# A change to a kernel

A Trainium2 kernel in raw Bass. Each change is traced through the code before it is run; then its result is given, and at the end why.

## The inputs

From the reference program:

~~~python
kernel_name = 'mk_seq_postln_d1_jaxref_r4_b46bf4'
~~~

The reference program's inputs, by name, type and shape:

~~~text
L0_attn_x: float32 [2, 2048, 256]
L0_attn_w_qkv: float32 [768, 256]
L0_attn_w_o: float32 [256, 256]
L0_attn_ln1_g: float32 [256]
L0_attn_ln1_b: float32 [256]
L0_attn_ln2_g: float32 [256]
L0_attn_ln2_b: float32 [256]
L0_attn_mlp_w1: float32 [1024, 256]
L0_attn_mlp_b1: float32 [1024]
L0_attn_mlp_w2: float32 [256, 1024]
L0_attn_mlp_b2: float32 [256]
L0_ffn_wqkv: float32 [2, 256, 1536]
L0_ffn_q_scale: float32 [2, 64]
L0_ffn_k_scale: float32 [2, 64]
L0_ffn_wo: float32 [2, 512, 256]
L0_ffn_ln_g: float32 [2, 256]
L0_ffn_ln_b: float32 [2, 256]
L0_ffn_w1: float32 [2, 256, 1364]
L0_ffn_b1: float32 [2, 1364]
L0_ffn_w2: float32 [2, 682, 256]
L0_ffn_b2: float32 [2, 256]
~~~

## The kernel

This version passes the check below. Parts that the changes do not touch are left out, as marked.

~~~python
from contextlib import ExitStack
import concourse.bass as bass
import numpy as np
from concourse import mybir
F32 = mybir.dt.float32
F32R = mybir.dt.float32r
I32 = mybir.dt.int32
ALU = mybir.AluOpType
ACT = mybir.ActivationFunctionType
AX = mybir.AxisListType
P = 128
B, SEQ, D = 2, 2048, 256
TOK = B * SEQ
NCH = TOK // P
U = 4
ITERS = NCH // U
KD = D // P
# ... lines 18 to 22 left out
SPLIT = 8
VRING = 4
MASKED = -1.0e30
BIG = 3.0e38
class Attention:
    def __init__(self, heads, dim, rows, row_step):
        self.NH, self.DH = heads, dim
# ... lines 30 to 35 left out
        self.KO = self.OC // P
        self.QKV = 3 * self.OC
        self.WCOLS = KD * self.QKV + self.KO * D
# ... lines 39 to 45 stand in the diff
        self.H, self.gated = hidden, gated
        self.TURNS, self.Y = turns, turns[2:6]
        self.Z, self.FIRST_Z = z_banks, first_z_banks
        self.EARLY = early
        self.NF = -(-hidden // P)
        self.rows = [min(P, hidden - P * f) for f in range(self.NF)]
# ... lines 52 to 55 left out
        self.WCOLS = KD * self.IN + self.NF * D
MLP_A = Mlp(4 * D, False, (0, 4, 5, 6, 7, 3), (1, 2), (0, 1), 4)
# ... lines 58 to 64 stand in the diff
    return n % (NCH // B) == 0
def a_keys(n):
    before, now = (n - 1) % 3, n % 3
    lo, hi = min(before, now), max(before, now)
    return slice(lo, hi + 1, hi - lo), (0 if now == lo else 1)
# ... lines 70 to 76 stand in the diff
def b_batch_first(n):
    return n % (NCH // B) == 0
# ... lines 79 to 84 left out
def build(nc, io):
# ... lines 86 to 90 left out
    with ctx:
        def sbuf(name, shape, dt=F32, at=ctx):
            return at.enter_context(nc.sbuf_tensor(name, shape, dt))
        def sem(name):
            return ctx.enter_context(nc.semaphore(name))
        psum = ctx.enter_context(nc.psum_tensor("psum", [P, 8, 512], F32))
        bank = [psum[:, i, :] for i in range(8)]
        work = bank[0:3]
        scores = bank[3:5]
        probs_t = bank[5:7]
        heads_out = bank[7]
        w_raw = sbuf("w_raw", [P, max(WA, WM)])
        wa_hi, wa_lo = sbuf("wa_hi", [P, WA], F32R), sbuf("wa_lo", [P, WA], F32R)
        wm_hi, wm_lo = sbuf("wm_hi", [P, WM], F32R), sbuf("wm_lo", [P, WM], F32R)
        ident = sbuf("ident", [P, P])
# ... lines 106 to 123 left out
        y_out = sbuf("y_out", [P, 2, D])
        x_in = sbuf("x_in", [P, U, 2, P])
        x_res = sbuf("x_res", [P, 2, D])
        b_h_hi, b_h_lo = sbuf("b_h_hi", [P, 2, D], F32R), sbuf("b_h_lo", [P, 2, D], F32R)
        h_hi, h_lo = b_h_hi[:, 0, :], b_h_lo[:, 0, :]
        a_o_hi, a_o_lo = b_h_hi[:, 1, :], b_h_lo[:, 1, :]
# ... lines 130 to 133 left out
        head_t, a_o = rope_in[:, 2:4, :].rearrange("p a d -> p (a d)"), mask[:]
# ... lines 135 to 156 left out
        a_ctx = ExitStack()
        z = sbuf("z", [P, D], at=a_ctx)
        h32 = sbuf("h32", [P, D], at=a_ctx)
        stats = sbuf("stats", [P, 6], at=a_ctx)
# ... lines 161 to 170 stand in the diff
        p_now, p_before = [sbuf(n, [P, 4, 4, P], at=a_ctx) for n in ("p_now", "p_before")]
        not_yet = sbuf("not_yet", [P, P], at=a_ctx)
        big = sbuf("big", [P, 1], at=a_ctx)
        wm_raw = sbuf("wm_raw", [P, MLP_A.WCOLS], at=a_ctx)
# ... lines 175 to 193 left out
        wa_loaded, wm_loaded = sem("wa_loaded"), sem("wm_loaded")
        wa_split, wm_split = sem("wa_split"), sem("wm_split")
        wa_hi_done, wm_hi_done = sem("wa_hi_done"), sem("wm_hi_done")
        def sems(prefix, names):
# ... lines 198 to 204 stand in the diff
            xt_ready h_hi h_lo projected v_copied q_squared k_squared norm2_part norm2_ready rnorm_ready
            rope_ready q_parts k_parts q_rot k_rot qk_t kt_hi qt_hi kt_copied qt_copied
# ... lines 207 to 211 left out
        MA = sems("ma", " ".join(n for n in mlp_names.split() if n not in ("hid_ready", "u_lo_pool", "out_store")))
# ... lines 213 to 225 left out
        def sp_attention_a(sp):
            S = SA
            def load(n):
                sp.dma_start(x_in[:, n % U, :, :].rearrange("p a d -> p (a d)"),
                             io["x"][n * P:n * P + P, :]).then_inc(S[f"load{n % U}"], 16)
            def load_residual(n):
                sp.dma_start(x_res[:, n % 2, :], io["x"][n * P:n * P + P, :]).then_inc(S[f"res{n % 2}"], 16)
            def store(n):
                sp.wait_ge(S["y_ready"], n + 1)
                sp.dma_start(x_mid[n * P:n * P + P, :], y_out[:, n % 2, :]).then_inc(S[f"store{n % 2}"], 16)
            load(0)
            sp.dma_start(ident[:], io["ident"]).then_inc(consts_loaded, 16)
            sp.dma_start(vec_a[:], io["vec_a"]).then_inc(consts_loaded, 16)
# ... lines 239 to 244 stand in the diff
            sp.wait_ge(consts_set, 1)
            sp.dma_start(x_mid_sh[0:1, :], zero_row[0:1, 0, :]).then_inc(first_zero_stored, 16)
# ... lines 247 to 263 left out
        def sp_attention(sp, layer, opening=False):
# ... lines 265 to 312 left out
        def sp_mlp(sp, c, S, layer, opening=False):
# ... lines 314 to 395 left out
        def _(sp):
# ... lines 397 to 399 left out
            sp.sem_inc(MA["store"], 32)
# ... lines 401 to 404 left out
            sp_mlp(sp, MLP_A, MA, None)
            for layer in range(LAYERS):
# ... lines 407 to 412 stand in the diff
            return nc.tensor.matmul(out, a_lo, b_hi, start=False, stop=last)
        def pe_attention_a(pe):
            c, S = ATT_A, SA
            W0, W1, W2, O = bank[0], bank[1], bank[2], bank[3]
# ... lines 417 to 419 left out
            wo_lo = wa_lo[:, KD * c.QKV:c.WCOLS].rearrange("p (k n) -> p k n", k=c.KO)
            def transpose_z(m):
# ... lines 422 to 431 stand in the diff
                    mm = product3(out[:, 0:w], h_hi[:, k * P:k * P + P], h_lo[:, k * P:k * P + P],
                                  wqkv_hi[:, k, c0:c0 + w], wqkv_lo[:, k, c0:c0 + w], k == 0, k == KD - 1)
                return mm
            def project_qk(n):
                if n == 0:
                    pe.wait_ge(wa_split, SPLIT)
# ... lines 438 to 574 stand in the diff
            transpose_o(NCH - 1)
            pe_mlp(pe, MLP_A, MA, None, opening=3)
            out_project(NCH - 1)
            pe.wait_ge(S["y_ready"], NCH)
        def pe_attention(pe, layer, opening=False):
            c, S, g0 = ATT_B, SB, layer * NCH
            W0, W1, W2, O = bank[0], bank[2], bank[1], bank[3]
# ... lines 582 to 587 left out
            def transpose_x(n):
# ... lines 589 to 598 left out
                src = x_in[:, n % U, :, :].rearrange("p a d -> p (a d)")
# ... lines 600 to 667 left out
            def transpose_probs(n, r):
                i = 2 * (g0 + n) + r
                pe.wait_ge(S["exp_ready"], i + 1)
                if n == NCH - 1 and r == 1:
                    pe.wait_ge(S["y_ready"], g0 + NCH - 2)
                now = a_keys(n)[1]
                for k in range(4):
                    for half in (now,) if b_batch_first(n) else (0, 1):
                        at = (k % 2) * 256 + half * P
                        mm = nc.tensor.transpose(bank[4 + 2 * r + k // 2][:, at:at + P], b_probs[:, r, k, half, :], ident[:])
                mm.then_inc(S["pt_ready"], 1)
# ... lines 679 to 780 left out
        def hidden_bank(c, f, part=0):
# ... lines 782 to 785 left out
        def pe_mlp(pe, c, S, layer, opening=None):
# ... lines 787 to 791 left out
            def transpose_z(t, banks):
                pe.wait_ge(S["z_ready"], t + 1)
                for k in range(KD):
                    for i in range(4):
                        mm = nc.tensor.transpose(bank[banks[k]][:, i * P:i * P + P], g_z[:, i, k * P:k * P + P], ident[:])
                mm.then_inc(S["xt_ready"], 1)
# ... lines 798 to 886 left out
        def split_low(eng, engine, raw, lo, hi, hi_done, done, cols, i, before):
            eng.wait_ge(hi_done, before * SPLIT + (i + 1))
            at = piece(cols, i)
            engine.tensor_tensor(lo[:, at], raw[:, at], hi[:, at].bitcast(F32), ALU.subtract).then_inc(done, 1)
        def dve_attention_a(v):
            c, S = ATT_A, SA
            W0, W1, W2 = bank[0], bank[1], bank[2]
            picks = not_yet[:].bitcast(I32).unsqueeze(1).to_broadcast([P, 4, P])
            def heads(ap):
                return ap.rearrange("p (h d) -> p h d", d=c.DH)
            def x_of(m):
                return x_in[:, m % U, :, :].rearrange("p a d -> p (a d)")
            def layer_norm_stats(m):
                v.wait_ge(S[f"load{m % U}"], 16 * (m // U + 1))
                nc.vector.bn_stats(stats[:], x_of(m)).then_inc(S["ln_step"], 1)
                v.wait_ge(S["ln_step"], 3 * m + 1)
                nc.vector.bn_aggr(mean_var[:], stats[:]).then_inc(S["ln_step"], 1)
                v.wait_ge(S["ln_step"], 3 * m + 2)
                nc.vector.tensor_scalar_add(var_eps[:], mean_var[:, 1:2], EPS).then_inc(S["ln_step"], 1)
            def normalize(m):
                v.wait_ge(S["ln_rstd"], m + 1)
                if m > 0:
                    v.wait_ge(S["xt_ready"], m)
                nc.vector.tensor_scalar(z[:], x_of(m), mean_var[:, 0:1], rstd[:], ALU.subtract,
                                        ALU.mult).then_inc(S["z_ready"], 1)
            def gain_bias(m):
                if m == 0:
                    v.wait_ge(consts_loaded, 32)
# ... lines 915 to 942 stand in the diff
                nc.vector.copy_predicated(s[:, :, now, :], picks, data).then_inc(S["max_ready"], 1)
                v.wait_ge(S["max_ready"], 2 * i + 1)
# ... lines 945 to 998 stand in the diff
            def heads(ap):
                return ap.rearrange("p (h d) -> p h d", d=c.DH)
            def h_low(n):
                v.wait_ge(S["h_hi"], g0 + n + 1)
                nc.vector.tensor_tensor(b_h_lo[:, n % 2, :], W2[:, 0:D], b_h_hi[:, n % 2, :].bitcast(F32),
                                        ALU.subtract).then_inc(S["h_lo"], 1)
            def norms(n, i):
                v.wait_ge(S[["q_squared", "k_squared"][i]], g0 + n + 1)
                nc.vector.tensor_reduce(norm2[:, 8 * i:8 * i + 8], heads(squares[i][:, n % 2, :]), AX.X,
                                        ALU.add).then_inc(S["norm2_part"], 1)
# ... lines 1009 to 1056 left out
            def copy_probs(n, r):
                i = 2 * (g0 + n) + r
                v.wait_ge(S["pt_ready"], i + 1)
                if i >= 2:
                    v.wait_ge(S["pv_done"], i - 1)
                b_copy_probs(nc.vector.tensor_copy, n, r, 1).then_inc(S["pt_dve"], 1)
# ... lines 1063 to 1073 left out
            def add_residual(n):
                v.wait_ge(S["wo_ready"], g0 + n + 1)
                v.wait_ge(S[f"res{n % 2}"], 16 * ((g0 + n) // 2 + 1))
                v.wait_ge(S[f"store{n % 2}"], 32 + 32 * ((g0 + n) // 2))
                nc.vector.tensor_tensor(y_out[:, n % 2, :], bank[b_out(n)][:, 0:D], x_res[:, n % 2, :], ALU.add).then_inc(S["y_ready"], 1)
# ... lines 1079 to 1165 left out
        def dve_mlp(v, c, S, layer, opening=None):
# ... lines 1167 to 1181 left out
            def normalize(t, slot):
                v.wait_ge(S["rstd"], t + 1)
                for i in range(4):
                    ins = nc.vector.tensor_scalar(g_z[:, i, :], ln_in(slot, i), g_mv[:, i, 0:1],
                                                  g_rstd[:, i:i + 1], ALU.subtract, ALU.mult)
                ins.then_inc(S["z_ready"], 1)
            def gain_bias(t):
                v.wait_ge(S["xt_ready"], t + 1)
                for k in range(KD):
                    nc.vector.tensor_scalar(g_h32[:, k, :], z_bank(c, t, k)[:], vec[:, g0c + k:g0c + k + 1],
                                            vec[:, g0c + 2 + k:g0c + 3 + k], ALU.mult, ALU.add).then_inc(S["h32_ready"], 1)
# ... lines 1193 to 1328 left out
        def split_high(a, raw, hi, loaded, hi_done, cols, i, before):
            a.wait_ge(loaded, before * 16 + 16)
            at = piece(cols, i)
            nc.scalar.activation(hi[:, at], raw[:, at], ACT.Copy).then_inc(hi_done, 1)
        def act_attention_a(a):
            c, S = ATT_A, SA
            W0, W1, W2, O = bank[0], bank[1], bank[2], bank[3]
            def h_high(m):
                a.wait_ge(S["h32_ready"], m + 1)
# ... lines 1338 to 1365 stand in the diff
                if i >= 2:
                    a.wait_ge(S["pt_ready"], i - 1)
                now = a_keys(n)[1]
                for k in range(4):
                    b, j = k // 2, k % 2
                    at = j * 256 + now * P
                    ins = nc.scalar.activation(a_probs[:, i % 2, k, :], bank[4 + 2 * (i % 2) + b][:, at:at + P], ACT.Exp,
# ... lines 1373 to 1420 stand in the diff
            W0, W1, W2 = bank[0], bank[2], bank[1]
            early = [bank[i] for i in mlp_behind(layer)[0].Z]
            def h_high(n):
                a.wait_ge(S["xt_ready"], g0 + n + 1)
                a.wait_ge(S["projected"], 3 * g0 + b_projected(n - 2, 2))
                nc.scalar.activation(b_h_hi[:, n % 2, :], W2[:, 0:D], ACT.Copy).then_inc(S["h_hi"], 1)
            def copy_qk(n, i):
                parts, squared = (("q_parts", "q_squared"), ("k_parts", "k_squared"))[i]
                a.wait_ge(S["projected"], 3 * g0 + b_projected(n, i))
                if g0 + n >= 2:
                    a.wait_ge(S[parts], 4 * (g0 + n - 1))
                src = (W0, W1)[i] if n else early[i]
# ... lines 1433 to 1462 left out
            def copy_probs(n, r):
                i = 2 * (g0 + n) + r
                a.wait_ge(S["pt_ready"], i + 1)
                if i >= 2:
                    a.wait_ge(S["pv_done"], i - 1)
                b_copy_probs(lambda out, src: nc.scalar.activation(out, src, ACT.Copy), n, r, 0).then_inc(S["pt_act"], 1)
# ... lines 1469 to 1473 left out
            def o_high(n):
                a.wait_ge(S["o_scaled"], g0 + n + 1)
                if g0 + n > 0:
                    a.wait_ge(S["wo_ready"], g0 + n)
                nc.scalar.activation(b_o_hi[:], b_o[:], ACT.Copy).then_inc(S["o_hi"], 1)
# ... lines 1479 to 1526 left out
        def act_mlp(a, c, S, layer, opening=False):
# ... lines 1528 to 1577 left out
        def pool_attention_a(pool):
            S = SA
            def inverse_std(m):
                pool.wait_ge(S["ln_step"], 3 * m + 3)
                if m > 0:
                    pool.wait_ge(S["z_ready"], m)
                nc.gpsimd.tensor_tensor(rstd[:], var_eps[:], minus_half[:, 0:1], ALU.pow).then_inc(S["ln_rstd"], 1)
            def h_low(m):
                pool.wait_ge(S["h_hi"], m + 1)
                nc.gpsimd.tensor_tensor(h_lo, h32[:], h_hi.bitcast(F32), ALU.subtract).then_inc(S["h_lo"], 1)
            def select(i):
                r = i % 4
                pool.wait_ge(S["pt_copied"], i + 1)
                now, before = p_now[:, r, :, :], p_before[:, r, :, :]
                if not a_batch_first(i // 4):
# ... lines 1593 to 1615 stand in the diff
            def tables(n):
                pool.wait_ge(S[f"load{n % U}"], b_load_count(layer, n))
                if n == 0:
                    pool.wait_ge(S["params"], 64 + 16 * layer)
# ... lines 1620 to 1622 left out
                nc.gpsimd.tensor_tensor(rope[:].rearrange("p a d -> p (a d)"), rope_in[:, n % U, :],
                                        rope_scale[:].rearrange("p a d -> p (a d)"), ALU.mult).then_inc(S["rope_ready"], 1)
# ... lines 1625 to 1639 left out
                nc.gpsimd.tensor_tensor(b_o_lo[:], b_o[:], b_o_hi[:].bitcast(F32), ALU.subtract).then_inc(S["o_lo"], 1)
# ... lines 1641 to 1675 left out
        def pool_mlp(pool, c, S, layer, opening=None):
            def inverse_std(t):
                pool.wait_ge(S["var"], t + 1)
                nc.gpsimd.tensor_tensor(g_rstd[:], g_ve[:], minus_half[:, 0:4], ALU.pow).then_inc(S["rstd"], 1)
# ... lines 1680 to 1751 left out
        part = w[i * tile:(i + 1) * tile]
# ... lines 1753 to 1780 left out
    dim, window, qk_scale = ATT_B.DH, P, 8.0
    half = np.arange(0, dim, 2, dtype=np.float32)
# ... lines 1783 to 1788 left out
    scale = np.power(base[None, :], power[:, None]).astype(np.float32)
# ... lines 1790 to 1793 left out
def kernel(L0_attn_x, L0_attn_w_qkv, L0_attn_w_o, L0_attn_ln1_g, L0_attn_ln1_b, L0_attn_ln2_g, L0_attn_ln2_b,
# ... lines 1795 to 1807 left out
    data = {
# ... lines 1809 to 1819 left out
        "b2_a": np.broadcast_to(np.asarray(L0_attn_mlp_b2), (P, D)),
        "b2_b": np.concatenate([np.broadcast_to(b2[l], (P, D)) for l in range(LAYERS)], 0),
# ... lines 1822 to 1827 stand in the diff
    }
    nc = bacc.Bacc("TRN2", target_bir_lowering=False, num_devices=1)
    arrays, io = {}, {}
    for name, arr in data.items():
        arrays[f"in_{name}"] = np.ascontiguousarray(arr)
        io[name] = nc.dram_tensor(f"in_{name}", arrays[f"in_{name}"].shape, F32, kind="ExternalInput").ap()
    io["out"] = nc.dram_tensor("out_x", (TOK, D), F32, kind="ExternalOutput").ap()
# ... lines 1835 to 1837 left out
~~~

## The check

Each version is built for the chip and then run in the instruction-level simulator with its race detector on. The run must end, and the outputs must be finite and agree with the reference within bounds. A version can fail by a data race, a semaphore race, a deadlock, NaN or inf, wrong values, a read of memory that it has not written, or a refusal by the build. The simulator fills memory that was never written with NaN and refuses most reads of bytes that still belong to an earlier tile.

## Change 1, to the kernel above

~~~diff
--- before.py
+++ after.py
@@ -39,7 +39,7 @@
     def head(self, p, i):
         row, tiles = p % self.HPT, 2 * (p // self.HPT)
         return (tiles + i) * self.HPT + row
-ATT_A = Attention(heads=16, dim=16, rows=48, row_step=64)
+ATT_A = Attention(heads=16, dim=16, rows=32, row_step=32)
 ATT_B = Attention(heads=8, dim=64, rows=64, row_step=64)
 class Mlp:
     def __init__(self, hidden, gated, turns, z_banks, first_z_banks, early):
@@ -58,7 +58,7 @@
 MLP_B = Mlp(int(D * 4 * 2 / 3), True, (0, 2, 6, 7, 1, 3), (4, 5), (0, 2), 2)
 WA = max(ATT_A.WCOLS, ATT_B.WCOLS)
 WM = max(MLP_A.WCOLS, MLP_B.WCOLS)
-A_FIRST, A_LAST = -3, NCH + 2
+A_FIRST, A_LAST = -4, NCH + 2
 def a_chunk(n):
     return 0 <= n < NCH
 def a_batch_first(n):
@@ -70,7 +70,7 @@
 def a_round(i):
     return i // 4, i % 4
 def a_steps():
-    return [(s, r, 4 * s + r) for s in range(A_FIRST, A_LAST) for r in range(4)]
+    return range(A_FIRST, A_LAST)
 B_FIRST, B_LAST = -3, NCH + 2
 def b_chunk(n):
     return 0 <= n < NCH
@@ -161,10 +161,13 @@
         mean_var = sbuf("mean_var", [P, 2], at=a_ctx)
         var_eps = sbuf("var_eps", [P, 1], at=a_ctx)
         rstd = sbuf("rstd", [P, 1], at=a_ctx)
-        q_stack = sbuf("q_stack", [P, 16, 4, 16], F32R, a_ctx)
-        k_stack = sbuf("k_stack", [P, 16, 4, 16], F32R, a_ctx)
-        q_t = sbuf("q_t", [P, 8, 2, P], F32R, a_ctx)
-        k_t = sbuf("k_t", [P, 8, 3, P], F32R, a_ctx)
+        q_twice = sbuf("q_twice", [P, 16, 2, 16], at=a_ctx)
+        k_twice = sbuf("k_twice", [P, 16, 2, 16], at=a_ctx)
+        q_rounded = sbuf("q_rounded", [P, 4, P], F32R, a_ctx)
+        q_t = sbuf("q_t", [P, 4, 2, P], F32R, a_ctx)
+        k_t = [sbuf(f"k_t_{h}", [P, 4, 3, P], F32R, a_ctx) for h in ("high", "low")]
+        row_kind = sbuf("row_kind", [P, 2], at=a_ctx)
+        sbuf("a_space", [P, 1534], at=a_ctx)
         v_aug = sbuf("v_aug", [P, VRING, 16, 32], at=a_ctx)
         a_probs = sbuf("a_probs", [P, 2, 4, P], at=a_ctx)
         a_neg_max = sbuf("a_neg_max", [P, 2, 4, 4], at=a_ctx)
@@ -198,7 +201,7 @@
             return {n: sem(f"{prefix}_{n}") for n in names.split()}
         SA = sems("a", """load0 load1 load2 load3 res0 res1 store0 store1 params phase_set
             ln_step ln_rstd z_ready xt_ready h32_ready h_hi h_lo
-            projected v_copied qk_hi qk_lo stack_t kt_copied qt_copied
+            projected v_copied qk_twice stack_t kt_hi kt_lo qt_rounded qt_ready
             scores_ready max_ready exp_ready pt_ready pt_copied select_ready pv_done head_copied
             out_steps o_ready o_hi o_lo y_ready""")
         SB = sems("b", """load0 load1 load2 load3 res0 res1 store0 store1 params
@@ -239,6 +242,7 @@
             load_attention_weights(sp, io["w_att_a"], None)
             load(1)
             sp.dma_start(not_yet[:], io["not_yet"]).then_inc(S["params"], 16)
+            sp.dma_start(row_kind[:], io["row_kind"]).then_inc(S["params"], 16)
             sp.dma_start(wm_raw[:], io["w_mlp_a"]).then_inc(wm_loaded, 16)
             load(2)
             load(3)
@@ -407,6 +411,8 @@
                 sp_attention(sp, layer)
                 sp_mlp(sp, MLP_B, MB, layer)
             sp.wait_ge(zero_rows_stored, 32 * LAYERS)
+        def a_out(n):
+            return bank[0 if n < NCH - 2 else 2]
         def product3(out, a_hi, a_lo, b_hi, b_lo, first, last):
             nc.tensor.matmul(out, a_hi, b_hi, start=first, stop=False)
             nc.tensor.matmul(out, a_hi, b_lo, start=False, stop=False)
@@ -422,10 +428,12 @@
                 pe.wait_ge(S["z_ready"], m + 1)
                 if m > 0:
                     pe.wait_ge(S["h32_ready"], m)
-                if a_chunk(m - 3):
-                    pe.wait_ge(S["pt_copied"], 4 * (m - 3) + 3)
+                if a_chunk(m - 2):
+                    pe.wait_ge(S["qt_ready"], m - 1)
+                if a_chunk(m - 4):
+                    pe.wait_ge(S["o_ready"], 2 * (m - 4) + 2)
                 for k in range(KD):
-                    mm = nc.tensor.transpose(W2[:, k * P:k * P + P], z[:, k * P:k * P + P], ident[:])
+                    mm = nc.tensor.transpose(W1[:, k * P:k * P + P], z[:, k * P:k * P + P], ident[:])
                 mm.then_inc(S["xt_ready"], 1)
             def project(out, c0, w):
                 for k in range(KD):
@@ -438,137 +446,144 @@
                 pe.wait_ge(S["h_hi"], n + 1)
                 pe.wait_ge(S["h_lo"], n + 1)
                 if n > 0:
-                    pe.wait_ge(S["kt_copied"], 2 * n)
+                    pe.wait_ge(S["kt_lo"], n)
+                if a_chunk(n - 4):
+                    pe.wait_ge(S["y_ready"], n - 3)
                 project(W0, 0, 512).then_inc(S["projected"], 1)
             def project_v(n):
+                pe.wait_ge(S["h32_ready"], min(n + 2, NCH))
                 if n > 0:
-                    pe.wait_ge(S["qt_copied"], 2 * n)
+                    pe.wait_ge(S["qt_ready"], n)
                 if n > 2:
                     pe.wait_ge(S["o_lo"], n - 2)
                 project(W1, 512, 256).then_inc(S["projected"], 1)
-            def transpose_tiles(out, stack, half):
-                src = stack[:].rearrange("p h s d -> p (h s d)").bitcast(F32)
-                for i in range(4):
-                    t = 4 * half + i
-                    mm = nc.tensor.transpose(out[:, i * P:i * P + P], src[:, t * P:t * P + P], ident[:])
+            def transpose_tiles(out, twice):
+                src = twice[:].rearrange("p h s d -> p (h s d)")
+                for t in range(4):
+                    mm = nc.tensor.transpose(out[:, t * P:t * P + P], src[:, t * P:t * P + P], ident[:])
                 mm.then_inc(S["stack_t"], 1)
-            def transpose_k(n, half):
-                if half == 0:
-                    pe.wait_ge(S["qk_lo"], 2 * n + 2)
-                else:
-                    pe.wait_ge(S["kt_copied"], 2 * n + 1)
-                transpose_tiles(W0, k_stack, half)
-            def transpose_q(n, half):
-                if half == 0:
-                    pe.wait_ge(S["v_copied"], n + 1)
-                else:
-                    pe.wait_ge(S["qt_copied"], 2 * n + 1)
-                transpose_tiles(W1, q_stack, half)
-            def scores(n, r):
-                i = 4 * n + r
-                if r % 2 == 0:
-                    pe.wait_ge(S["kt_copied"], 2 * n + r // 2 + 1)
-                    pe.wait_ge(S["qt_copied"], 2 * n + r // 2 + 1)
-                if i >= 2:
-                    pe.wait_ge(S["exp_ready"], i - 1)
+            def transpose_k(n):
+                pe.wait_ge(S["qk_twice"], 2 * n + 2)
+                transpose_tiles(W0, k_twice)
+            def transpose_q(n):
+                pe.wait_ge(S["v_copied"], n + 1)
+                transpose_tiles(W1, q_twice)
+            def scores(n, p):
+                if p == 0:
+                    pe.wait_ge(S["kt_lo"], n + 1)
+                    pe.wait_ge(S["qt_ready"], n + 1)
+                if n + p > 0:
+                    pe.wait_ge(S["exp_ready"], 4 * n + 2 * p)
                 pair, now = a_keys(n)
                 for j in range(2):
-                    for b in range(2):
-                        t, rows = 2 * r + j, slice(64 * b, 64 * b + 48)
-                        out = bank[4 + 2 * (i % 2) + b][:, j * 256:j * 256 + 256].rearrange("p (a k) -> p a k", a=2)
-                        if a_batch_first(n):
-                            mm = nc.tensor.matmul(out[:, now, :], q_t[rows, t, n % 2, :], k_t[rows, t, n % 3, :],
-                                                  start=True, stop=True)
-                        else:
-                            mm = nc.tensor.matmul(out, q_t[rows, t, n % 2, :], k_t[rows, t, pair, :], start=True, stop=True)
-                mm.then_inc(S["scores_ready"], 1)
+                    t = 2 * p + j
+                    for part in range(2):
+                        for g in range(4):
+                            rows = slice(32 * g, 32 * g + 32)
+                            out = bank[4 + g][:, j * 256:j * 256 + 256].rearrange("p (a k) -> p a k", a=2)
+                            if a_batch_first(n):
+                                mm = nc.tensor.matmul(out[:, now, :], q_t[rows, t, n % 2, :], k_t[part][rows, t, n % 3, :],
+                                                      start=part == 0, stop=part == 1)
+                            else:
+                                mm = nc.tensor.matmul(out, q_t[rows, t, n % 2, :], k_t[part][rows, t, pair, :],
+                                                      start=part == 0, stop=part == 1)
+                mm.then_inc(S["scores_ready"], 2)
             def transpose_probs(i):
-                n, r = a_round(i)
                 pe.wait_ge(S["exp_ready"], i + 1)
                 if i > 0:
                     pe.wait_ge(S["pt_copied"], i)
-                if r == 3 or i == 0:
-                    pe.wait_ge(S["h32_ready"], min(n + 4 if r == 3 else 3, NCH))
-                if r == 1 and n >= 2:
-                    pe.wait_ge(S["y_ready"], n - 1)
-                if r == 2 and n >= 1:
-                    pe.wait_ge(S["o_ready"], 2 * n)
                 for k in range(4):
                     mm = nc.tensor.transpose(W2[:, k * P:k * P + P], a_probs[:, i % 2, k, :], ident[:])
                 mm.then_inc(S["pt_ready"], 1)
-            def values(i):
-                n, r = a_round(i)
-                if r == 0:
+            def values(n, p):
+                if p == 0:
                     pe.wait_ge(S["v_copied"], n + 1)
                     if n > 0:
                         pe.wait_ge(S["head_copied"], n)
-                pe.wait_ge(S["select_ready"], i + 1)
+                pe.wait_ge(S["select_ready"], 4 * n + 2 * p + 2)
                 blocks = [(n, p_now)] if a_batch_first(n) else [(n - 1, p_before), (n, p_now)]
-                for m, probs_of in blocks:
-                    for g in range(4):
-                        mm = nc.tensor.matmul(O[32 * g:32 * g + 32, r * P:r * P + P], v_aug[:, m % VRING, 4 * r + g, :],
-                                              probs_of[:, r, 2 * (g % 2) + g // 2, :], start=(m == blocks[0][0]), stop=(m == n),
-                                              tile_position=(0, 32 * g))
+                for j in range(2):
+                    t = 2 * p + j
+                    for m, probs_of in blocks:
+                        for g in range(4):
+                            mm = nc.tensor.matmul(O[32 * g:32 * g + 32, t * P:t * P + P], v_aug[:, m % VRING, 4 * t + g, :],
+                                                  probs_of[:, 2 * p + g // 2, 2 * (g % 2) + j, :],
+                                                  start=(m == blocks[0][0]), stop=(m == n), tile_position=(0, 32 * g))
                 mm.then_inc(S["pv_done"], 1)
             def transpose_heads(n):
                 pe.wait_ge(S["head_copied"], n + 1)
-                pe.wait_ge(S["pt_copied"], min(4 * n + 6, 4 * NCH))
+                pe.wait_ge(S["qt_ready"], min(n + 3, NCH))
                 if n > 0:
-                    pe.wait_ge(S["y_ready"], n)
+                    pe.wait_ge(S["o_lo"], n)
+                if n == NCH - 2:
+                    pe.wait_ge(MA["h32_ready"], KD)
                 for r in range(4):
-                    mm = nc.tensor.transpose(W2[:, r * P:r * P + P], head_t[:, r * P:r * P + P], ident[:])
+                    mm = nc.tensor.transpose(W1[:, r * P:r * P + P], head_t[:, r * P:r * P + P], ident[:])
                 mm.then_inc(S["out_steps"], 1)
             def transpose_o(n):
                 pe.wait_ge(S["o_ready"], 2 * n + 2)
-                pe.wait_ge(S["qt_copied"], 2 * min(n + 3, NCH))
-                if n >= NCH - 2:
-                    pe.wait_ge(MA["h32_ready"], KD)
                 for k in range(KD):
-                    mm = nc.tensor.transpose(W1[:, k * P:k * P + P], a_o[:, k * P:k * P + P], ident[:])
+                    mm = nc.tensor.transpose(W1[:, D + k * P:D + k * P + P], a_o[:, k * P:k * P + P], ident[:])
                 mm.then_inc(S["out_steps"], 1)
             def out_project(n):
                 pe.wait_ge(S["o_hi"], n + 1)
                 pe.wait_ge(S["o_lo"], n + 1)
-                pe.wait_ge(S["pt_copied"], min(4 * n + 9, 4 * NCH))
+                if n < NCH - 2:
+                    pe.wait_ge(S["kt_lo"], min(n + 4, NCH))
+                else:
+                    pe.wait_ge(S["pt_copied"], 4 * NCH)
+                if n == NCH - 3:
+                    pe.wait_ge(MA["h32_ready"], KD)
+                if n == NCH - 1:
+                    pe.wait_ge(S["y_ready"], n)
                 for k in range(KD):
-                    mm = product3(W2[:, 0:D], a_o_hi[:, k * P:k * P + P], a_o_lo[:, k * P:k * P + P],
+                    mm = product3(a_out(n)[:, 0:D], a_o_hi[:, k * P:k * P + P], a_o_lo[:, k * P:k * P + P],
                                   wo_hi[:, k, :], wo_lo[:, k, :], k == 0, k == KD - 1)
                 mm.then_inc(S["out_steps"], 1)
-            for s, r, i in a_steps():
-                if i > 4 * NCH:
+            for s in a_steps():
+                if s == NCH:
                     break
                 if a_chunk(s):
-                    scores(s, r)
-                if 0 <= i - 3 < 4 * NCH:
-                    values(i - 3)
-                if r == 0:
-                    if a_chunk(s + 2):
-                        transpose_z(s + 2)
-                    if a_chunk(s - 2):
-                        transpose_o(s - 2)
-                    if a_chunk(s + 1):
-                        project_qk(s + 1)
-                if r == 1 and a_chunk(s + 1):
+                    scores(s, 0)
+                if a_chunk(s - 1):
+                    transpose_probs(4 * s - 1)
+                if a_chunk(s - 2):
+                    transpose_o(s - 2)
+                if a_chunk(s + 2):
+                    transpose_z(s + 2)
+                if a_chunk(s + 1):
+                    project_qk(s + 1)
+                if a_chunk(s):
+                    transpose_probs(4 * s)
+                if a_chunk(s - 1):
+                    values(s - 1, 1)
+                if a_chunk(s + 1):
                     project_v(s + 1)
-                if r == 2 and a_chunk(s - 2):
-                    out_project(s - 2)
-                if r == 3 and a_chunk(s - 1):
-                    transpose_heads(s - 1)
-                if r >= 2 and a_chunk(s + 1):
-                    transpose_k(s + 1, r - 2)
-                    transpose_q(s + 1, r - 2)
-                if 0 <= i - 1 < 4 * NCH:
-                    transpose_probs(i - 1)
-                if (s, r) == (NCH - 1, 1):
-                    pe.wait_ge(S["kt_copied"], 2 * NCH)
-                    pe.wait_ge(S["qt_copied"], 2 * NCH)
+                if s == NCH - 1:
+                    pe.wait_ge(S["kt_lo"], NCH)
+                    pe.wait_ge(S["qt_ready"], NCH)
+                    pe.wait_ge(S["y_ready"], NCH - 3)
                     pe.wait_ge(S["o_lo"], NCH - 2)
                     pe_mlp(pe, MLP_A, MA, None, opening="z")
-            values(4 * NCH - 2)
+                if a_chunk(s):
+                    scores(s, 1)
+                    transpose_probs(4 * s + 1)
+                if a_chunk(s + 1):
+                    transpose_k(s + 1)
+                    transpose_q(s + 1)
+                if a_chunk(s):
+                    transpose_probs(4 * s + 2)
+                    values(s, 0)
+                if a_chunk(s - 2):
+                    out_project(s - 2)
+                if a_chunk(s - 1):
+                    transpose_heads(s - 1)
+            transpose_probs(4 * NCH - 1)
+            transpose_o(NCH - 2)
+            pe.wait_ge(S["y_ready"], NCH - 2)
             pe_mlp(pe, MLP_A, MA, None, opening=0)
+            values(NCH - 1, 1)
             out_project(NCH - 2)
-            values(4 * NCH - 1)
-            pe.wait_ge(S["exp_ready"], 4 * NCH)
             pe_mlp(pe, MLP_A, MA, None, opening=1)
             transpose_heads(NCH - 1)
             pe_mlp(pe, MLP_A, MA, None, opening=2)
@@ -915,28 +930,31 @@
                 v.wait_ge(S["xt_ready"], m + 1)
                 if m > 0:
                     v.wait_ge(S["h_lo"], m)
+                if a_chunk(m - 4):
+                    v.wait_ge(S["o_hi"], m - 3)
                 for k in range(KD):
-                    ins = nc.vector.tensor_scalar(h32[:, k * P:k * P + P], W2[:, k * P:k * P + P],
+                    ins = nc.vector.tensor_scalar(h32[:, k * P:k * P + P], W1[:, k * P:k * P + P],
                                                   vec_a[:, k:k + 1], vec_a[:, 2 + k:3 + k], ALU.mult, ALU.add)
                 ins.then_inc(S["h32_ready"], 1)
-            def split_qk_low(n):
-                v.wait_ge(S["qk_hi"], 2 * n + 2)
-                nc.vector.scalar_tensor_tensor(q_stack[:, :, 2, :], heads(W0[:, 0:256]), -c.DH ** -0.5,
-                                               q_stack[:, :, 0, :].bitcast(F32), ALU.mult, ALU.subtract).then_inc(S["qk_lo"], 1)
-                nc.vector.tensor_tensor(k_stack[:, :, 1, :], heads(W0[:, 256:512]), k_stack[:, :, 0, :].bitcast(F32),
-                                        ALU.subtract).then_inc(S["qk_lo"], 1)
-            def copy_q_t(n, half):
-                v.wait_ge(S["stack_t"], 4 * n + 2 * half + 2)
+            def low_k_t(n):
+                v.wait_ge(S["kt_hi"], n + 1)
+                now = n % 3
+                nc.vector.tensor_tensor(k_t[1][:, :, now, :], W0[:].rearrange("p (t q) -> p t q", q=P),
+                                        k_t[0][:, :, now, :].bitcast(F32), ALU.subtract).then_inc(S["kt_lo"], 1)
+            def finish_q_t(n):
+                v.wait_ge(S["qt_rounded"], n + 1)
+                if n == 0:
+                    v.wait_ge(S["params"], 32)
                 if n >= 2:
-                    v.wait_ge(S["scores_ready"], 4 * (n - 2) + 2 * half + 2)
-                nc.vector.tensor_copy(q_t[:, 4 * half:4 * half + 4, n % 2, :],
-                                      W1[:].rearrange("p (t q) -> p t q", q=P)).then_inc(S["qt_copied"], 1)
+                    v.wait_ge(S["scores_ready"], 4 * (n - 2) + 4)
+                nc.vector.scalar_tensor_tensor(q_t[:, :, n % 2, :], W1[:].rearrange("p (t q) -> p t q", q=P), row_kind[:, 0:1],
+                                               q_rounded[:].bitcast(F32), ALU.mult, ALU.subtract).then_inc(S["qt_ready"], 1)
             def maxima(i):
                 n, r = a_round(i)
                 s = psum[:, 4 + 2 * (i % 2):6 + 2 * (i % 2), :].rearrange("p b (j a k) -> p (b j) a k", j=2, a=2)
                 now = a_keys(n)[1]
                 if i == 0:
-                    v.wait_ge(S["params"], 16)
+                    v.wait_ge(S["params"], 32)
                     v.wait_ge(consts_set, 1)
                 v.wait_ge(S["scores_ready"], i + 1)
                 data = big[:].unsqueeze(2).to_broadcast([P, 4, P]) if a_batch_first(n) else s[:, :, 1 - now, :]
@@ -945,54 +963,52 @@
                 nc.vector.tensor_reduce(a_neg_max[:, n % 2, r, :], s[:, :, now, :], AX.X, ALU.min).then_inc(S["max_ready"], 1)
             def normalize_heads(n):
                 v.wait_ge(S["out_steps"], 3 * n + 1)
-                src = W2[:].rearrange("p (h d) -> p h d", d=32)
+                src = W1[:].rearrange("p (h d) -> p h d", d=32)
                 nc.vector.reciprocal(a_inv[:], src[:, :, 16]).then_inc(S["o_ready"], 1)
                 v.wait_ge(S["o_ready"], 2 * n + 1)
                 nc.vector.tensor_tensor(heads(a_o), src[:, :, 0:16], a_inv[:].unsqueeze(2).to_broadcast([P, 16, 16]),
                                         ALU.mult).then_inc(S["o_ready"], 1)
             def split_o(n):
                 v.wait_ge(S["o_hi"], n + 1)
-                nc.vector.tensor_tensor(a_o_lo, W1[:, 0:D], a_o_hi.bitcast(F32), ALU.subtract).then_inc(S["o_lo"], 1)
+                nc.vector.tensor_tensor(a_o_lo, W1[:, D:2 * D], a_o_hi.bitcast(F32), ALU.subtract).then_inc(S["o_lo"], 1)
             def add_residual(n):
                 v.wait_ge(S["out_steps"], 3 * n + 3)
                 v.wait_ge(S[f"res{n % 2}"], 16 * (n // 2 + 1))
                 v.wait_ge(S[f"store{n % 2}"], 16 + 16 * (n // 2))
-                nc.vector.tensor_tensor(y_out[:, n % 2, :], W2[:, 0:D], x_res[:, n % 2, :], ALU.add).then_inc(S["y_ready"], 1)
-            for s, r, i in a_steps():
-                if r == 0 and a_chunk(s):
-                    copy_q_t(s, 1)
-                if r == 3 and a_chunk(s + 1):
-                    copy_q_t(s + 1, 0)
+                nc.vector.tensor_tensor(y_out[:, n % 2, :], a_out(n)[:, 0:D], x_res[:, n % 2, :], ALU.add).then_inc(S["y_ready"], 1)
+            for s in a_steps():
+                if a_chunk(s - 2):
+                    normalize_heads(s - 2)
+                if s == NCH:
+                    dve_mlp(v, MLP_A, MA, None, opening=3)
                 if a_chunk(s):
-                    maxima(i)
-                if r == 0:
-                    if a_chunk(s + 2):
-                        gain_bias(s + 2)
-                        if s + 2 == 0:
-                            for k in range(SPLIT):
-                                split_low(v, nc.vector, w_raw, wa_lo, wa_hi, wa_hi_done, wa_split, c.WCOLS, k, 0)
-                    if a_chunk(s - 2):
-                        split_o(s - 2)
-                if r == 1 and a_chunk(s + 1):
-                    split_qk_low(s + 1)
-                if r == 2:
-                    if a_chunk(s - 2):
-                        add_residual(s - 2)
-                    if a_chunk(s + 3):
-                        layer_norm_stats(s + 3)
-                if r == 3:
-                    if a_chunk(s - 1):
-                        normalize_heads(s - 1)
-                    if a_chunk(s + 3):
-                        normalize(s + 3)
-                if (s, r) == (NCH - 3, 2):
+                    maxima(4 * s)
+                    maxima(4 * s + 1)
+                if a_chunk(s + 2):
+                    gain_bias(s + 2)
+                    if s + 2 == 0:
+                        for k in range(SPLIT):
+                            split_low(v, nc.vector, w_raw, wa_lo, wa_hi, wa_hi_done, wa_split, c.WCOLS, k, 0)
+                if a_chunk(s - 2):
+                    split_o(s - 2)
+                if a_chunk(s + 3):
+                    normalize(s + 3)
+                if s == NCH - 2:
+                    dve_mlp(v, MLP_A, MA, None, opening=1)
+                if a_chunk(s + 4):
+                    layer_norm_stats(s + 4)
+                if a_chunk(s):
+                    maxima(4 * s + 2)
+                    maxima(4 * s + 3)
+                if a_chunk(s + 1):
+                    low_k_t(s + 1)
+                    finish_q_t(s + 1)
+                if s == NCH - 3:
                     dve_mlp(v, MLP_A, MA, None, opening=0)
-                if (s, r) == (NCH - 2, 0):
-                    dve_mlp(v, MLP_A, MA, None, opening=1)
-                if (s, r) == (NCH - 1, 2):
+                if s == NCH - 1:
                     dve_mlp(v, MLP_A, MA, None, opening=2)
-                if (s, r) == (NCH, 0):
-                    dve_mlp(v, MLP_A, MA, None, opening=3)
+                if a_chunk(s - 2):
+                    add_residual(s - 2)
         def dve_attention(v, layer, opening=False):
             c, S, g0 = ATT_B, SB, layer * NCH
             W0, W1, W2, O = bank[0], bank[2], bank[1], bank[3]
@@ -1338,28 +1354,35 @@
                 if m > 0:
                     a.wait_ge(S["projected"], 2 * m)
                 nc.scalar.activation(h_hi, h32[:], ACT.Copy).then_inc(S["h_hi"], 1)
-            def split_qk_high(n):
+            def copy_twice(n, i):
                 a.wait_ge(S["projected"], 2 * n + 1)
-                if n == 0:
-                    a.wait_ge(S["phase_set"], 1)
-                else:
-                    a.wait_ge(S["stack_t"], 4 * n)
-                for i, scale, out in ((0, -c.DH ** -0.5, q_stack[:, :, 0:2, :]), (1, 1.0, k_stack[:, :, 0:3:2, :])):
-                    src = W0[:, i * 256:i * 256 + 256].rearrange("p (h d) -> p h d", d=c.DH)
-                    nc.scalar.activation(out, src.unsqueeze(2).to_broadcast([P, c.NH, 2, c.DH]), ACT.Copy,
-                                         scale=scale).then_inc(S["qk_hi"], 1)
+                if n > 0:
+                    a.wait_ge(S["stack_t"], 2 * n)
+                src = W0[:, i * 256:i * 256 + 256].rearrange("p (h d) -> p h d", d=c.DH)
+                nc.scalar.activation((q_twice, k_twice)[i][:], src.unsqueeze(2).to_broadcast([P, c.NH, 2, c.DH]), ACT.Copy,
+                                     scale=(-c.DH ** -0.5, 1.0)[i]).then_inc(S["qk_twice"], 1)
             def copy_v(n):
                 a.wait_ge(S["projected"], 2 * n + 2)
                 if n >= VRING:
-                    a.wait_ge(S["pv_done"], 4 * (n - VRING + 1) + 4)
+                    a.wait_ge(S["pv_done"], 2 * (n - VRING + 1) + 2)
+                if n == 0:
+                    a.wait_ge(S["phase_set"], 1)
                 nc.scalar.activation(v_aug[:, n % VRING, :, 0:16], W1[:, 0:256].rearrange("p (h d) -> p h d", d=16),
                                      ACT.Copy).then_inc(S["v_copied"], 1)
-            def copy_k_t(n, half):
-                a.wait_ge(S["stack_t"], 4 * n + 2 * half + 1)
+            def round_k_t(n):
+                a.wait_ge(S["stack_t"], 2 * n + 1)
                 if n >= 3:
-                    a.wait_ge(S["scores_ready"], 4 * (n - 2) + 2 * half + 2)
-                nc.scalar.activation(k_t[:, 4 * half:4 * half + 4, n % 3, :], W0[:].rearrange("p (t q) -> p t q", q=P),
-                                     ACT.Copy).then_inc(S["kt_copied"], 1)
+                    a.wait_ge(S["scores_ready"], 4 * (n - 2) + 4)
+                nc.scalar.activation(k_t[0][:, :, n % 3, :], W0[:].rearrange("p (t q) -> p t q", q=P),
+                                     ACT.Copy).then_inc(S["kt_hi"], 1)
+            def round_q_t(n):
+                a.wait_ge(S["stack_t"], 2 * n + 2)
+                if n == 0:
+                    a.wait_ge(S["params"], 32)
+                else:
+                    a.wait_ge(S["qt_ready"], n)
+                nc.scalar.activation(q_rounded[:].rearrange("p t q -> p (t q)"), W1[:], ACT.Copy,
+                                     scale=row_kind[:, 1:2]).then_inc(S["qt_rounded"], 1)
             def exponentials(i):
                 n, r = a_round(i)
                 a.wait_ge(S["max_ready"], 2 * i + 2)
@@ -1373,48 +1396,56 @@
                                                bias=a_neg_max[:, n % 2, r, k:k + 1], scale=-1.0)
                 ins.then_inc(S["exp_ready"], 1)
             def copy_probs(i):
-                r = i % 4
+                n, r = a_round(i)
                 a.wait_ge(S["pt_ready"], i + 1)
-                if i >= 4:
-                    a.wait_ge(S["pv_done"], i - 3)
+                if n > 0:
+                    a.wait_ge(S["pv_done"], 2 * (n - 1) + r // 2 + 1)
                 nc.scalar.activation(p_now[:, r, :, :].rearrange("p h q -> p (h q)"), W2[:], ACT.Copy).then_inc(S["pt_copied"], 1)
             def copy_heads(n):
-                a.wait_ge(S["pv_done"], 4 * n + 4)
+                a.wait_ge(S["pv_done"], 2 * n + 2)
                 if n > 0:
                     a.wait_ge(S["out_steps"], 3 * n - 2)
                 nc.scalar.activation(head_t, O[:], ACT.Copy).then_inc(S["head_copied"], 1)
             def o_high(n):
                 a.wait_ge(S["out_steps"], 3 * n + 2)
-                if n > 0:
-                    a.wait_ge(S["out_steps"], 3 * n)
-                nc.scalar.activation(a_o_hi, W1[:, 0:D], ACT.Copy).then_inc(S["o_hi"], 1)
-            for s, r, i in a_steps():
-                if 0 <= i - 2 < 4 * NCH:
-                    copy_probs(i - 2)
-                if r == 0 and a_chunk(s):
-                    copy_k_t(s, 1)
-                if r == 3 and a_chunk(s + 1):
-                    copy_k_t(s + 1, 0)
-                if r == 2 and a_chunk(s + 1):
+                a.wait_ge(S["xt_ready"], min(n + 5, NCH))
+                nc.scalar.activation(a_o_hi, W1[:, D:2 * D], ACT.Copy).then_inc(S["o_hi"], 1)
+            for s in a_steps():
+                if a_chunk(s - 1):
+                    copy_probs(4 * s - 1)
+                if a_chunk(s - 2):
+                    o_high(s - 2)
+                if a_chunk(s):
+                    exponentials(4 * s)
+                if a_chunk(s + 1):
+                    copy_twice(s + 1, 1)
+                if a_chunk(s):
+                    exponentials(4 * s + 1)
+                    copy_probs(4 * s)
+                if a_chunk(s + 1):
+                    copy_twice(s + 1, 0)
                     copy_v(s + 1)
-                if 0 <= i - 1 < 4 * NCH:
-                    exponentials(i - 1)
-                if r == 1 and a_chunk(s + 1):
-                    split_qk_high(s + 1)
-                if r == 0:
-                    if a_chunk(s - 2):
-                        o_high(s - 2)
-                    if s + 2 == 0:
-                        for k in range(SPLIT):
-                            split_high(a, w_raw, wa_hi, wa_loaded, wa_hi_done, c.WCOLS, k, 0)
-                if r == 2:
-                    if a_chunk(s - 1):
-                        copy_heads(s - 1)
-                    if 4 <= s < 4 + SPLIT:
-                        split_high(a, wm_raw, wm_hi, wm_loaded, wm_hi_done, MLP_A.WCOLS, s - 4, 0)
-                if r == 3 and a_chunk(s + 2):
+                if a_chunk(s - 1):
+                    copy_heads(s - 1)
+                if a_chunk(s):
+                    copy_probs(4 * s + 1)
+                if a_chunk(s + 1):
+                    round_k_t(s + 1)
+                if a_chunk(s):
+                    exponentials(4 * s + 2)
+                if a_chunk(s + 1):
+                    round_q_t(s + 1)
+                if a_chunk(s):
+                    exponentials(4 * s + 3)
+                    copy_probs(4 * s + 2)
+                if a_chunk(s + 2):
                     h_high(s + 2)
-                if (s, r) == (NCH - 1, 3):
+                if s + 2 == 0:
+                    for k in range(SPLIT):
+                        split_high(a, w_raw, wa_hi, wa_loaded, wa_hi_done, c.WCOLS, k, 0)
+                if 4 <= s < 4 + SPLIT:
+                    split_high(a, wm_raw, wm_hi, wm_loaded, wm_hi_done, MLP_A.WCOLS, s - 4, 0)
+                if s == NCH - 1:
                     act_mlp(a, MLP_A, MA, None, opening=True)
         def act_attention(a, layer, opening=False):
             c, S, g0 = ATT_B, SB, layer * NCH
@@ -1593,23 +1624,25 @@
                     nc.gpsimd.affine_select(before, now, [[0, 4], [-1, P]], ALU.is_ge, 0.0, base=-1, channel_multiplier=1)
                 nc.gpsimd.affine_select(now, now, [[0, 4], [1, P]], ALU.is_ge, 0.0, base=0, channel_multiplier=-1).then_inc(
                     S["select_ready"], 1)
-            nc.gpsimd.memset(q_stack[:].rearrange("p h s d -> p (h s d)").bitcast(F32), 0.0)
-            nc.gpsimd.memset(k_stack[:].rearrange("p h s d -> p (h s d)").bitcast(F32), 0.0)
             nc.gpsimd.memset(v_aug[:].rearrange("p n h d -> p (n h d)"), 1.0).then_inc(S["phase_set"], 1)
             pool.wait_ge(consts_set, 1)
-            for s, r, i in a_steps():
-                if r == 0 and a_chunk(s + 1):
+            for s in a_steps():
+                if a_chunk(s + 1):
                     h_low(s + 1)
-                if 0 <= i - 2 < 4 * NCH:
-                    select(i - 2)
-                if r == 2 and a_chunk(s + 3):
-                    inverse_std(s + 3)
-                if r == 1 and 5 <= s < 5 + SPLIT:
+                if a_chunk(s - 1):
+                    select(4 * s - 2)
+                    select(4 * s - 1)
+                if 5 <= s < 5 + SPLIT:
                     split_low(pool, nc.gpsimd, wm_raw, wm_lo, wm_hi, wm_hi_done, wm_split, MLP_A.WCOLS, s - 5, 0)
-                if (s, r) == (NCH - 3, 2):
+                if s == NCH:
+                    pool_mlp(pool, MLP_A, MA, None, opening=1)
+                if a_chunk(s):
+                    select(4 * s)
+                    select(4 * s + 1)
+                if a_chunk(s + 4):
+                    inverse_std(s + 4)
+                if s == NCH - 3:
                     pool_mlp(pool, MLP_A, MA, None, opening=0)
-                if (s, r) == (NCH, 0):
-                    pool_mlp(pool, MLP_A, MA, None, opening=1)
             pool.wait_ge(S["y_ready"], NCH)
         def pool_attention(pool, layer, opening=False):
             S, g0 = SB, layer * NCH
@@ -1822,6 +1855,7 @@
         "rope": rope_tables(),
         "rope_scale": np.concatenate([np.broadcast_to(np.concatenate([qs[l], swap(qs[l]), ks[l], swap(ks[l])]), (P, D))
                                       for l in range(LAYERS)], 0),
+        "row_kind": np.stack([np.arange(P) // 16 % 2, np.arange(P) // 16 % 2 * 2 - 1], 1).astype(np.float32),
         "not_yet": np.triu(np.ones((P, P), np.float32), 1),
         "mask_b": mask_b,
         "ident": np.eye(P, dtype=np.float32),
~~~

### Trace

1. The hunks in order.
   - `ATT_A` rows and step become 32. `A_FIRST` becomes -4, and `a_steps` yields whole chunks.
   - SBUF: stacks give way to `q_twice`, `k_twice`, `q_rounded`, a smaller `q_t`, two `k_t`, `row_kind` and `a_space`.
   - Semaphores `qk_twice`, `kt_hi`, `kt_lo`, `qt_rounded`, `qt_ready` replace five others.
   - SP loads `row_kind` on `params`. `a_out` picks bank 0 or 2.
   - PE: z, o and head transposes go to bank 1, and scores cover four row groups in banks 4 to 7. `values` takes half a chunk, and the schedule is new.
   - DVE, ACT and Pool get matching helpers and loops. The host adds `row_kind`.

2. Space, in words per partition. Old: 1024 + 1024 + 2048 + 3072 = 7168. New: 512 + 512 + 512 + 1024 + 2·1536 + 2 + 1534 = 7168. The sum is identical.

3. Is the split arithmetic right? `row_kind` is (0,-1) for the first 16 rows of each 32 and (1,+1) for the next. With Q the scaled, negated query, `q_rounded` is round(-Q), then round(Q). `W1 * row_kind[:,0] - q_rounded` gives round(Q), then Q-round(Q). `k_twice` gives K in both halves; `k_t[0]` is its rounding and `k_t[1]` the remainder. Two accumulated matmuls give (Qhi+Qlo)(Khi+Klo), the full product.

4. Head order. Tile t, group g is head 4t+g with t=2p+j. Round r=2p+g//2 views banks 4+2(r%2)+b, b=g%2, and probability index k=2b+j. `values` reads `probs_of[:, 2 * p + g // 2, 2 * (g % 2) + j, :]` with `v_aug[..., 4 * t + g, :]`. These agree.

5. Accumulation bits. In bank 4+g, j=0 runs part 0 with start and part 1 without. Only then does j=1 start and clear the bank's bits, when the j=0 sum is finished. The four row groups target four different banks, so the row-tile collision named in the Trainium skill (PSUM page) does not arise. In `values` each g has its own quadrant and each t finishes before the next.

6. Operand legality. `slice(96, 128)` is a new start partition with no `tile_position` argument, while `values` names its position. The Trainium skill's tensor engine page allows rows at 0/32/64/96. Whether the builder infers 96 is not on the printed lines, so this stays a risk. `finish_q_t` has one PSUM input, an SBUF scalar and an SBUF input, which is legal; so is the per-partition scale on the ACT copy.

7. Score banks. `scores(n,p)` waits `exp_ready >= 4n+2p`, so n=5, p=1 needs 22: both rounds of p=0 are out of all four banks. It adds 2, giving 24; `maxima(22)` needs 23 and `maxima(23)` needs 24. The single last increment covers both.

8. Bank 0. `project_qk(n)` waits `kt_lo >= n` and `y_ready >= n-3`. At s=6 it writes chunk 7 and needs y_ready 4, which is `add_residual(3)`; `out_project(3)` ran in step 5. `out_project(4)` in step 6 waits kt_lo 8, the chunk 7 low part. `transpose_k` waits both `qk_twice` copies. Closed.

9. Bank 1, step 6. `transpose_o(4)` waits o_ready 10. `transpose_z(8)` waits qt_ready 7 and o_ready 10. ACT `o_high(4)` waits xt_ready 9, so it does not read under PE's z writes. `gain_bias(8)` waits o_hi 5, so DVE does not read beside ACT. `project_v(7)` waits h32_ready 9 and o_lo 5; `split_o(4)` is the fifth. `transpose_q(7)` waits v_copied 8. `round_q_t` precedes `finish_q_t` through `qt_rounded`. `transpose_heads(5)` waits qt_ready 8 and o_lo 5. Every pair is ordered.

10. Bank 2 holds probabilities only, each transpose waiting `pt_copied >= i`, until `out_project(NCH - 2)` waits 4·NCH. The last one waits `y_ready >= NCH-1`.

11. SBUF reuse. `copy_probs` waits `pv_done >= 2(n-1)+r//2+1`, the half that read both its rounds; `select` follows through `pt_copied`, covering `p_before` too. The `k_t` slot of chunk n was last read by chunk n-2: 4(n-2)+4. The `q_t` slot has the same count for n-2. `copy_v` waits values of n-3, the last reader of v[n-4]. The old `out_steps 3n` wait in `o_high` is implied by 3n+2, which no other order of increments can reach.

12. First trips. s=-4: stats(0), inverse_std(0). s=-3: normalize(0), stats(1). s=-2: transpose_z(0), gain_bias(0), weight splits, normalize(1), h_high(0). s=-1: Pool h_low(0); PE transpose_z(1), project_qk(0), project_v(0), which needs h32_ready 2. gain_bias(1) needs h_lo 1, already possible. `round_q_t(0)` waits params 32, both loads. `copy_v(0)` waits `phase_set`. No cycle.

13. A middle trip for deadlock. PE scores(s,0) needs step s-1 results. Copying 4s-1 follows its transpose, o_high follows transpose_z, exp(4s) follows maxima(4s). `copy_heads(s-1)` needs values(s-1,1), which needs select(4s-1), which needs copy 4s-1: acyclic. round_k_t needs transpose_k, after transposing 4s+1, whose exp is earlier on ACT. add_residual closes the step after out_project.
    `layer_norm_stats(s+4)` now comes earlier against stores; the SP loop pacing those loads is left out.

14. Last trips. Before the "z" opening, PE waits kt_lo and qt_ready NCH, y_ready NCH-3 and o_lo NCH-2, freeing banks 0 and 1. out_project(NCH-3) and transpose_heads(NCH-2) wait `MA["h32_ready"]`. `transpose_probs(4 * NCH - 1)` has waited exp_ready 4·NCH before opening 0, so banks 4 to 7 are free; y_ready NCH-2 frees bank 0. DVE opening 3 now stands before `split_o(NCH-2)`, which PE needs after opening 0. If opening 3 needed a later PE opening it would hang; its lines are left out.

15. Weighing: no printed line yields a fault. The riskiest new access is bank 1 shared by z and o, closed by `a.wait_ge(S["xt_ready"], min(n + 5, NCH))` and `v.wait_ge(S["o_hi"], m - 3)`. The residual risks are a build refusal of row 96 and a tail or load-order hang. The forecast is a pass.

Verdict before the run: it passes the check (chance of passing: 71 in 100).

### Result

The version passed the check. It also gave the right result on a Trainium2 chip.

## Why change 1 passed

A near version failed with a data race:

~~~text
PsumBankConflict: PSUM bank conflict (core 0): DVE READ(psum) and the earlier Activation READ(psum) both use PSUM bank 1, partitions 0-31, and nothing orders them: the earlier instruction is Activation instruction #69 and engine DVE is only synchronized with Activation instructions through #67.
Prior Instruction I-22662 : ACT Activation wait:S[a_xt_ready]>=5 out=[dt.float32r@b_h_hi_set+256:[[512, 128], [1, 256]]] in=[dt.float32@psum_set+768:[[4096, 128], [1, 256]], 0, 1, 0] func=ActivationFunctionType.Copy  update:S[a_o_hi]++1
[cut]
~~~

From that version to this one:

~~~diff
--- before.py
+++ after.py
@@ -931,4 +931,6 @@
                 if m > 0:
                     v.wait_ge(S["h_lo"], m)
+                if a_chunk(m - 4):
+                    v.wait_ge(S["o_hi"], m - 3)
                 for k in range(KD):
                     ins = nc.vector.tensor_scalar(h32[:, k * P:k * P + P], W1[:, k * P:k * P + P],
~~~

The tightest place is PSUM bank 1, which now holds both the z transposes (`W1[:, k * P:k * P + P]`) and the attention output (`W1[:, D + k * P:D + k * P + P]`). ACT reads the second half in `o_high`; DVE reads the first half in `gain_bias`. The columns are disjoint, but the bank and quadrants are the same, and the Trainium skill's PSUM page says that two engines reading there at once collide, reads included.

`o_high(n)` waits `xt_ready >= min(n + 5, NCH)`, the same increment that lets `gain_bias(n + 4)` start. That wait keeps ACT off PE's writes but releases both readers together. `v.wait_ge(S["o_hi"], m - 3)`, with m = n + 4, makes DVE wait for o_hi n + 1, which is `o_high(n)` itself.

The near version lacks only this wait. Its message shows the ACT read of `psum_set+768` with `wait:S[a_xt_ready]>=5` and `update:S[a_o_hi]++1`: offset 768 is bank 1 (512) plus D (256), so this is `o_high(0)`. The DVE instruction is cut off; it is likely `gain_bias(4)`. The deciding rule comes from the skill page and the message together.

The trace in hindsight. The forecast was right. Step 9 decided it: "`gain_bias(8)` waits o_hi 5, so DVE does not read beside ACT", and step 15 named the same line as the riskiest place. Recounted for chunk 8: m - 3 = 5, the increment of `o_high(4)`, which itself waits xt_ready 9.

One count in step 1 is false: the new semaphores do not "replace five others". The diff removes four names, `qk_hi`, `qk_lo`, `kt_copied` and `qt_copied`, and keeps `stack_t`; nothing later in the trace rests on that count. Step 14's "DVE opening 3 now stands before `split_o(NCH-2)`" is true: at s = NCH the guard `a_chunk(s - 2)` makes `split_o(s - 2)` the call for NCH-2, and the old loop had opening 3 after it.

The result settles step 6's doubt about the rows starting at 96, step 13's about load pacing, and step 14's about the tail, the last two of which rested on left-out lines.

To carry over. When a change puts two tiles into one PSUM bank, check every pair of engines that touch the bank, reads against reads and disjoint columns included. One semaphore increment that releases both readers does not order them.
